# A change to a kernel

A Trainium2 kernel in raw Bass for eight cores. Each change is traced through the code before it is run; then its result is given, and at the end why.

## The inputs

From the reference program:

~~~python
kernel_name = 'mk_flamingo_gated_d1_seqx_r2_7ab65c'
~~~

The reference program's inputs, by name, type and shape, before any split over the cores:

~~~text
x: float32 [4, 1024, 512]
ctx_1024: float32 [4, 2048, 512]
mask_BxS2_ik0: int32 [4, 2048]
g_xattn: float32 [1]
g_ffn: float32 [1]
L0_xattn_Wq: float32 [512, 512]
L0_xattn_bq: float32 [512]
L0_xattn_Wk: float32 [512, 512]
L0_xattn_bk: float32 [512]
L0_xattn_Wv: float32 [512, 512]
L0_xattn_bv: float32 [512]
L0_ffn_m1: float32 [512, 64]
L0_ffn_m2: float32 [64, 32, 64]
L0_ffn_mb: float32 [32, 64]
L0_ffn_w1: float32 [512, 32, 64]
L0_ffn_w2: float32 [64, 32, 512]
L0_ffn_b2: float32 [512]
~~~

## The kernel

This version passes the check below. Parts that the changes do not touch are left out, as marked.

~~~python
from collections import namedtuple
from contextlib import ExitStack
from math import prod
import concourse.bass as bass
from concourse import mybir
F32 = mybir.dt.float32
F16 = mybir.dt.float16
I32 = mybir.dt.int32
ACT = mybir.ActivationFunctionType
ALU = mybir.AluOpType
AX_X = mybir.AxisListType.X
P = 128
B, SQ, SKV, D, H = 4, 1024, 2048, 512, 16
CORES = 8
W = D // H
SCALE = float(W) ** -0.5
MASKED = 10000.0
EPS = 1e-5
D1, D2 = 32, 64
DFF = D1 * D2
DL = 64
KT = D // P
FT = DFF // P
N = 512
BANKS = 8
HG = P // W
GROUPS = H // HG
CC = SKV // N
JT = SKV // P
ST = N // P
HALF = KT // 2
LN_STEPS = 10
HI0, HI1, LO, MASK_ROW, ONE_ROW, ROWS = 0, W, 2 * W, 3 * W, 3 * W + 1, 3 * W + 2
ITEMS = HG * ST * CC
assert N * CORES == B * SQ
def item_column(h, s, c):
    return (h * ST + s) * CC + c
def chunk_items(g, c):
    return [("max", g, c, h, s) for h in range(HG) for s in range(ST)]
LEAD = 2
SETS = [(c, g, s) for c, g in ((0, 0), (0, 1), (1, 0), (1, 1), (2, 0), (3, 0), (2, 1)) for s in range(ST)]
TURN_AFTER = SETS.index((CC - 1, 0, ST - 1))
LATER = chunk_items(1, CC - 1)
# ... lines 44 to 48 left out
def carve(arena, at, shape, dt):
    size = prod(shape) * (4 if dt in (F32, I32) else 2)
    view = arena[:, at // 2:(at + size) // 2]
    if dt != F16:
        view = view.bitcast(dt)
    names = "abcd"[:len(shape)]
    sizes = dict(zip(names, shape))
    return view.rearrange(f"p ({' '.join(names)}) -> p {' '.join(names)}", **sizes)
ARENA = 91136
AT_STAGE = {1: 0, 0: 8192, 2: 16384}
AT_W = {"k": 24576, "v": 32768, "q": 40960}
AT_SPILL, AT_PAIR_H, AT_PAIR_L = 49152, 57344, 65536
AT_OUT_H, AT_MASK, AT_ONES = 73728, 86016, 90112
AT_PROBS = {(0, 0): AT_STAGE[1], (0, 1): AT_W["k"], (1, 0): AT_W["v"], (1, 1): AT_PAIR_H}
AT_SUMS = (AT_PAIR_L, AT_OUT_H)
# ... lines 64 to 90 left out
def norm_root(act, n, small, sqrt_done, step):
    act.wait_ge(step, LN_STEPS * n + 4)
    act.activation(small[:, 1, :], small[:, 0, :], ACT.Sqrt).then_inc(sqrt_done, 1)
def pair_product(pe, out, left, right, tiles=range(KT), start=True, stop=True):
    for k in tiles:
        (lh, ll), (rh, rl) = left(k), right(k)
        pe.matmul(out, lh, rh, start=start and k == tiles[0], stop=False)
        pe.matmul(out, lh, rl, start=False, stop=False)
        last = pe.matmul(out, ll, rh, start=False, stop=stop and k == tiles[-1])
    return last
def project(nc, ctx, arena, ident, banks, x, ctxT, mask, WqT, WkT, WvT, bq, bk, stacks, V, maxima, neg_max, shift, shift_loaded, w1, w2,
            w_spilled, spill_stored, g_attn, g_ffn, gate):
    K, Q = stacks
    RING = 4
    STAGES = 3
    LOADS = ["k", "c0", "x", "q", "v", "c1", "c2", "c3"]
    load_of = {name: n for n, name in enumerate(LOADS)}
    SPLITS = ["k", "c0", "q", "v", "c1", "c2", "c3"]
    split_of = {name: n for n, name in enumerate(SPLITS)}
    PAIR = {"c0": 0, "x": 1, "c1": 1, "c2": 0, "c3": 1}
    STEPS = [("K", 0, m) for m in range(GROUPS)] + [("T", 0, k) for k in range(KT)]
# ... lines 112 to 115 left out
    def number(kind, c, at):
        return STEPS.index((kind, c, at))
    SPILL_RING = 4
    SPILL_COLS = DFF // 2
    SPILLS = 2 * KT * DFF // SPILL_COLS
    SPILL_F = SPILL_COLS // D
    OUT_RING = 4
    _first = number("K", 1, 1)
    SPILL_STEPS = [_first + (len(STEPS) - _first) * i // SPILLS for i in range(SPILLS)]
    C3_PIECE = sum(n < number("V", 1, ST - 1) for n in SPILL_STEPS)
    FIRST_SET = number("V", 0, 0)
    assert FIRST_SET + len(SETS) == len(STEPS)
    TURN_STEP = FIRST_SET + TURN_AFTER + 2
    two_step = [n for n, step in enumerate(STEPS) if step[0] != "V"]
    LOS = {n: i for i, n in enumerate(two_step)}
    def sb(name, shape, dt):
        return ctx.enter_context(nc.sbuf_tensor(name, shape, dt))
    def sem(name):
        return ctx.enter_context(nc.semaphore("p_" + name))
# ... lines 135 to 138 left out
    pair_l = carve(arena, AT_PAIR_L, (2, KT, N), F16)
    out_h = carve(arena, AT_OUT_H, (3, GROUPS, N), F16)
    out_l = V[:, 3 * ST:, :].rearrange("p j d -> p (j d)").bitcast(F16).rearrange("p (i g n) -> p i g n", i=2, g=GROUPS)
    mask_spread = V[:, 2 * ST:3 * ST, :].rearrange("p j d -> p (j d)").bitcast(I32)
# ... lines 143 to 181 left out
    HIGHS, LOWS = 16 * 2 * HG, 16 * HG
    ROW_DMAS = 2 + GROUPS
    SET_AT, LOWEST = 1, -3.0e38
    def wait_loaded(eng, name, half):
        n = load_of[name]
        eng.wait_ge(loaded[n % STAGES][half], 16 * (n // STAGES + 1))
    def hi_number(name, half):
        return 2 * half + split_of[name] if name in ("k", "c0") else 2 * split_of[name] + half
    def spill_place(n):
        return part(source(("c1", "c2")[n % SPILL_RING // 2]), n % 2)
    def spill_out(n):
        pair, half = (w_pair["q"], spill_pair)[n % OUT_RING // 2], n % 2
        return pair[:, :, half * HALF:(half + 1) * HALF, :]
    def part(tensor, half):
        return tensor[:, half * HALF:(half + 1) * HALF, :]
    def source(name):
        return stage[load_of[name] % STAGES]
    def split_to(name, pairs, w):
        return pairs[:, PAIR[name]] if name[0] == "c" else w[name]
    def hi_buffer(kind, c):
        return 2 if kind == "Q" else c % 2
    def lo_buffer(kind, c):
        turn = ["K0", "Q0", "K1", "K2", "K3"].index(f"{kind}{c}")
        return turn % 2, [None, None, low_stored["K0"], low_stored["Q0"], low_stored["K1"]][turn]
    def bank_of(n):
        return banks[:, RING + n % RING if STEPS[n][0] == "T" else n % RING, :]
    def sets_of(c):
        return [i for i, item in enumerate(SETS) if item[0] == c]
    def sync(sp):
        srcs = {"k": WkT, "v": WvT, "q": WqT}
        def load(name, halves=range(2)):
            n = load_of[name]
            for half in halves:
                to = part(stage[n % STAGES], half)
                if name == "x":
                    src = x[half * HALF * P:(half + 1) * HALF * P, :].rearrange("(s p) d -> p s d", p=P)
# ... lines 218 to 221 left out
                else:
                    src = srcs[name][half * HALF * P:(half + 1) * HALF * P, :].rearrange("(k p) o -> p k o", p=P)
                sp.dma_start(to, src).then_inc(loaded[n % STAGES][half], 16)
        def store(out, kind, c):
            sp.wait_ge(lo_done, LOS[number(kind, c, GROUPS - 1)] + 1)
            hi, lo = out_h[:, hi_buffer(kind, c)], out_l[:, lo_buffer(kind, c)[0]]
            low_at, high_at = (LO, (HI0, HI1)) if kind == "K" else (HI1, (HI0, LO))
            def rows(at, src, stored):
                for h in range(HG):
                    to = out[at:at + W, h, c] if kind == "K" else out[at:at + W, :, h, :]
                    sp.dma_start(to, src[h * W:(h + 1) * W]).then_inc(stored[f"{kind}{c}"], 16)
            rows(low_at, lo, low_stored)
            for at in high_at:
                rows(at, hi, high_stored)
        for half in range(2):
            load("k", [half])
# ... lines 238 to 245 left out
        sp.dma_start(mask_spread, mask[0:CC, :].rearrange("c n -> (c n)").partition_broadcast(P)).then_inc(spread_loaded, 16)
        for n, g in enumerate((g_attn, g_ffn)):
            sp.dma_start(gate[:, 0, n:n + 1], g.partition_broadcast(P)).then_inc(gates_loaded, 16)
        sp.wait_ge(bank_filled, number("T", 0, KT - 1) + 1)
# ... lines 250 to 266 left out
    def gpsimd(pool):
# ... lines 268 to 273 left out
        def split_lo_of(name):
            for half in range(2):
                pool.wait_ge(split_hi, hi_number(name, half) + 1)
                pool.tensor_tensor(part(split_to(name, pair_l, w_l), half), part(source(name), half),
                                   part(split_to(name, pair_h, w_h), half), ALU.subtract
                                   ).then_inc(split_lo[name], 1)
        def spill_load(n):
            m = n % (SPILLS // 2)
            if n < SPILLS // 2:
                src = w1[m // 2 * P:(m // 2 + 1) * P, m % 2 * SPILL_COLS:(m % 2 + 1) * SPILL_COLS].rearrange(
                    "p (f d) -> p f d", d=D)
            else:
                src = w2[m * SPILL_F * P:(m + 1) * SPILL_F * P, :].rearrange("(f p) d -> p f d", p=P)
            pool.dma_start(spill_place(n), src).then_inc(spill_loaded[n % SPILL_RING], 16)
        def spill_split(n):
            pool.wait_ge(spill_hi, n + 1)
            to = spill_out(n)
            pool.tensor_tensor(to[:, 1], spill_place(n), to[:, 0], ALU.subtract).then_inc(spill_lo, 1)
            pool.wait_ge(spill_lo, n + 1)
            pool.dma_start(w_spilled[n].rearrange("p i (f d) -> p i f d", d=D), to).then_inc(spill_stored[n % OUT_RING], 16)
            if n + SPILL_RING < SPILLS:
                spill_load(n + SPILL_RING)
        pool.wait_ge(ln_step, LN_STEPS)
        split_lo_of("q")
        split_lo_of("v")
        for i, name in enumerate(("c1", "c2")):
            split_lo_of(name)
            pool.wait_ge(split_lo[name], 2)
            spill_load(2 * i)
            spill_load(2 * i + 1)
        for n in range(SPILLS):
            if n == C3_PIECE:
                split_lo_of("c3")
            spill_split(n)
    def scalar(act):
        def split(name, halves=range(2)):
            if name == "c1":
                act.wait_ge(bank_filled, number("Q", 0, GROUPS - 1) + 1)
            elif name == "c2":
                act.wait_ge(bank_filled, number("V", 0, ST - 1) + 1)
            elif name == "c3":
                act.wait_ge(bank_filled, number("V", 1, ST - 1) + 1)
            for half in halves:
                wait_loaded(act, name, half)
                act.activation(part(split_to(name, pair_h, w_h), half), part(source(name), half), ACT.Copy
                               ).then_inc(split_hi, 1)
        def leave(n):
            kind, c, at = STEPS[n]
            bank = bank_of(n)
            if kind == "K" and c >= 2 and at == 0:
                act.wait_ge(high_stored[f"K{c - 2}"], HIGHS)
            if kind == "K" and c >= 2:
                act.wait_ge(set_filled, 2 * (sets_of(c - 2)[-1] + 1))
            act.wait_ge(bank_filled, n + 1)
            if kind == "V":
                if c == 2:
                    act.wait_ge(spread_ready, 1)
                if c == 3:
                    act.wait_ge(low_stored["K2"], LOWS)
                    act.wait_ge(low_stored["K3"], LOWS)
                act.activation(V[:, c * ST + at, :], bank, ACT.Copy).then_inc(values_out, 1)
                return
            if kind == "K":
                ins = act.activation(out_h[:, hi_buffer(kind, c), at, :], bank, ACT.Identity, bias=bk_f[:, at:at + 1])
            elif kind == "Q":
                if at == 0:
                    act.wait_ge(bias_ready, 1)
                ins = act.activation(out_h[:, hi_buffer(kind, c), at, :], bank, ACT.Identity, bias=bq_s[:, at:at + 1])
            else:
                ins = act.activation(pair_h[:, PAIR["x"], at, :], bank, ACT.Copy)
            ins.then_inc(hi_done, 1)
        def spill_hi_of(n):
            act.wait_ge(spill_loaded[n % SPILL_RING], 16 * (n // SPILL_RING + 1))
            if n >= OUT_RING:
                act.wait_ge(spill_stored[n % OUT_RING], 16 * (n // OUT_RING))
            act.activation(spill_out(n)[:, 0], spill_place(n), ACT.Copy).then_inc(spill_hi, 1)
        act.wait_ge(ident_ready, 1)
        act.activation(warm[:], ident[:, 0:1], ACT.Sqrt)
        for half in range(2):
            split("k", [half])
            split("c0", [half])
        norm_root(act, 0, small, sqrt_done, ln_step)
        split("q")
        act.wait_ge(consts_loaded, 16 * 2)
        for n, (kind, c, at) in enumerate(STEPS):
            leave(n)
            if (kind, at) == ("T", KT - 1):
                split("v")
            if (kind, at) == ("Q", GROUPS - 1):
                split("c1")
            if (kind, c, at) == ("V", 0, ST - 1):
                split("c2")
            if (kind, c, at) == ("V", 1, ST - 1):
                split("c3")
            if (kind, c, at) == ("K", 2, 0):
                act.wait_ge(gates_loaded, 16 * 2)
                act.activation(gate[:, 1, :], gate[:, 0, :], ACT.Tanh)
            if n in SPILL_STEPS:
                spill_hi_of(SPILL_STEPS.index(n))
    def vector(dve):
        def weight_lo(name, halves=range(2)):
            for half in halves:
                dve.wait_ge(split_hi, hi_number(name, half) + 1)
                dve.tensor_tensor(part(split_to(name, pair_l, w_l), half), part(source(name), half),
                                  part(split_to(name, pair_h, w_h), half), ALU.subtract).then_inc(split_lo[name], 1)
        def leave(n):
            kind, c, at = STEPS[n]
            bank = bank_of(n)
            if kind == "V":
                return
            if kind in "KQ" and at == 0:
                before = lo_buffer(kind, c)[1]
                if before is not None:
                    dve.wait_ge(before, LOWS)
            dve.wait_ge(hi_done, LOS[n] + 1)
            if kind == "T":
                ins = dve.tensor_tensor(pair_l[:, PAIR["x"], at, :], bank, pair_h[:, PAIR["x"], at, :], ALU.subtract)
            else:
                bias = bk_f if kind == "K" else bq_s
                ins = dve.scalar_tensor_tensor(out_l[:, lo_buffer(kind, c)[0], at, :], bank, bias[:, at:at + 1],
                                               out_h[:, hi_buffer(kind, c), at, :], ALU.add, ALU.subtract)
            ins.then_inc(lo_done, 1)
        def maximum(i, h):
            c, g, s = SETS[i]
            bank, column = banks[:, RING + h, :], item_column(h, s, c)
            if h == 0 or h == HG - 1:
                dve.wait_ge(set_filled, 2 * i + (1 if h == 0 else 2))
            dve.tensor_tensor_reduce(out=bank, in0=bank, in1=mask_b[:, c * N:(c + 1) * N], scale=1.0, scalar=LOWEST,
                                     op0=ALU.add, op1=ALU.max, accum_out=maxima[:, g, column:column + 1]
                                     ).then_inc(set_free, 1)
        def first_shift():
            dve.wait_ge(pads_ready, 1)
            dve.wait_ge(set_free, HG * (TURN_AFTER + 1))
            dve.tensor_reduce(neg_max[:, 0:HG * ST], maxima[:, 0, :].rearrange("p (r c) -> p r c", c=CC),
                              AX_X, ALU.max, negate=True).then_inc(neg_max_ready, 1)
        def turn():
            dve.wait_ge(turn_filled, 1)
            dve.tensor_copy(shift[:, 0, :], banks[0:HG * ST, RING, 0:P]).then_inc(turn_left, 1)
        def norm_rows():
            rows = source("x")
            for s in range(ST):
                wait_loaded(dve, "x", s // HALF)
                last = dve.bn_stats(stats[:, s, :], rows[:, s, :])
            last.then_inc(ln_step, 1)
            norm_statistics(dve, 0, moments, stats, small, ln_step)
            norm_scale(dve, 0, small, sqrt_done, ln_step, SCALE)
            dve.wait_ge(ln_step, 9)
            for s in range(ST):
                last = dve.tensor_scalar(rows[:, s, :], rows[:, s, :], moments[:, 2, s:s + 1], small[:, 4, s:s + 1],
                                         ALU.subtract, ALU.mult)
            last.then_inc(ln_step, 1)
        for half in range(2):
            weight_lo("k", [half])
            weight_lo("c0", [half])
        norm_rows()
        dve.wait_ge(consts_loaded, 16 * 2)
        dve.tensor_scalar(bq_s[:], bq_f[:], SCALE, None, ALU.mult).then_inc(bias_ready, 1)
        for n, (kind, c, at) in enumerate(STEPS):
            if n > 0:
                leave(n - 1)
            if (kind, at) == ("Q", 1):
                dve.wait_ge(spread_loaded, 16)
                dve.tensor_scalar(mask_b[:], mask_spread, MASKED, -MASKED, ALU.mult, ALU.add).then_inc(spread_ready, 1)
            if n == FIRST_SET:
                dve.wait_ge(spread_ready, 1)
            if n == TURN_STEP - 1:
                first_shift()
            if n == TURN_STEP:
                turn()
            if n >= FIRST_SET:
                for h in range(HG):
                    maximum(n - FIRST_SET, h)
        leave(len(STEPS) - 1)
    def tensor(pe):
        def weight(name, cols):
            return lambda k: (w_h[name][:, k, cols], w_l[name][:, k, cols])
        def moving(name, cols=slice(0, N)):
            return lambda k: (pair_h[:, PAIR[name], k, cols], pair_l[:, PAIR[name], k, cols])
        def leaving(n):
            if STEPS[n][0] == "V":
                pe.wait_ge(values_out, sum(step[0] == "V" for step in STEPS[:n + 1]))
            else:
                pe.wait_ge(lo_done, LOS[n] + 1)
        def step(n):
            kind, c, at = STEPS[n]
            bank = bank_of(n)
            cols = slice(at * P, (at + 1) * P)
            if kind == "T":
                if at == 0:
                    pe.wait_ge(ident_ready, 1)
                    pe.wait_ge(ln_step, LN_STEPS)
                for s in range(ST):
                    last = pe.transpose(bank[:, s * P:(s + 1) * P], source("x")[:, s, cols], ident[:])
                last.then_inc(bank_filled, 1)
                return
            leaving(n - RING)
            if kind == "V" and (c, at) == (0, 0):
                pe.wait_ge(split_lo["v"], 2)
            left, right = {"K": (weight("k", cols), moving(f"c{c}")),
                           "V": (moving(f"c{c}", cols), weight("v", slice(0, D)))}[kind]
            for k in range(KT):
                if kind == "K" and at == 0 and k % HALF == 0:
                    pe.wait_ge(split_lo[f"c{c}"], k // HALF + 1)
                last = pair_product(pe, bank, left, right, [k], start=(k == 0), stop=(k == KT - 1))
                if k == KT - 1:
                    last.then_inc(bank_filled, 1)
                if k == 0 and n == TURN_STEP:
                    turn()
                if k == SET_AT:
                    maxima_set(n - FIRST_SET)
        def queries():
            def products(w, lo, last):
                for m in range(GROUPS):
                    n = number("Q", 0, m)
                    cols = slice(m * P, (m + 1) * P)
                    if w is w_h and not lo:
                        pe.wait_ge(lo_done, LOS[number("K", 0, m)] + 1)
                    for k in range(KT):
                        if m == 0 and w is w_h:
                            pe.wait_ge(lo_done if lo else hi_done, LOS[number("T", 0, k)] + 1)
                        x = pair_l if lo else pair_h
                        ins = pe.matmul(bank_of(n), w["q"][:, k, cols], x[:, PAIR["x"], k, :],
                                        start=(w is w_h and not lo and k == 0), stop=(last and k == KT - 1))
                    if last:
                        ins.then_inc(bank_filled, 1)
            pe.wait_ge(split_hi, hi_number("q", 1) + 1)
            products(w_h, False, False)
            pe.wait_ge(split_lo["q"], 2)
            products(w_l, False, False)
            products(w_h, True, True)
        def first_keys():
            groups = [slice(m * P, (m + 1) * P) for m in range(GROUPS)]
            def products(w, pair, half, start=False):
                for m, cols in enumerate(groups):
                    for k in range(half * HALF, (half + 1) * HALF):
                        pe.matmul(banks[:, m, :], w["k"][:, k, cols], pair[:, PAIR["c0"], k, :],
                                  start=start and k == 0, stop=False)
            pe.wait_ge(split_hi, hi_number("c0", 0) + 1)
            products(w_h, pair_h, 0, True)
            pe.wait_ge(split_lo["k"], 1)
            products(w_l, pair_h, 0)
            pe.wait_ge(split_lo["c0"], 1)
            products(w_h, pair_l, 0)
            pe.wait_ge(split_lo["k"], 2)
            pe.wait_ge(split_lo["c0"], 2)
            for m, cols in enumerate(groups):
                pair_product(pe, banks[:, m, :], weight("k", cols), moving("c0"), range(HALF, KT), start=False
                             ).then_inc(bank_filled, 1)
        def maxima_set(i):
            c, g, s = SETS[i]
            pe.wait_ge(hi_done, LOS[number("K", c, g)] + 1)
            if c == 0 and s == 0:
                pe.wait_ge(hi_done, LOS[number("Q", 0, g)] + 1)
            if i == TURN_STEP - FIRST_SET:
                pe.wait_ge(turn_left, 1)
            for h in range(HG):
                if i > 0 and h == 0:
                    pe.wait_ge(set_free, HG * i - 1)
                if i > 0 and h == HG - 1:
                    pe.wait_ge(set_free, HG * i)
                rows = slice(h * W, (h + 1) * W)
                last = pe.matmul(banks[:, RING + h, :], out_h[rows, hi_buffer("Q", 0), g, s * P:(s + 1) * P],
                                 out_h[rows, hi_buffer("K", c), g, :], start=True, stop=True)
                if h >= HG - 2:
                    last.then_inc(set_filled, 1)
        def turn():
            pe.wait_ge(neg_max_ready, 1)
            pe.wait_ge(set_free, HG * (TURN_STEP - FIRST_SET - 1) + 1)
            pe.transpose(banks[:, RING, 0:P], neg_max[:], ident[:]).then_inc(turn_filled, 1)
        first_keys()
        for n in range(number("T", 0, 0), number("Q", 0, 0)):
            step(n)
        queries()
        for n in range(FIRST_SET, len(STEPS)):
            step(n)
    return Stage(sync, gpsimd, scalar, vector, tensor, {
        "bank_filled": bank_filled, "steps": len(STEPS), "values_out": values_out, "set_free": set_free,
        "rows_stored": rows_stored, "rows": 16 * ROW_DMAS, "high_stored": high_stored, "highs": HIGHS,
        "low_stored": low_stored, "lows": LOWS, "c3_split": split_lo["c3"]})
def attend(nc, ctx, arena, before, ident, banks, x, bv, stacks, V, maxima, neg_max, shift, shift_loaded, w_spilled, spill_stored,
           x_f, heads, den, gate, w1_h, w1_l, w2_h, w2_l, m1, m2, mb, m1_f, m1_h, m1_l, m2_f, m2_1, m2_2, m1_ready, m2_ready, bias_ready):
    K, Q = stacks
    PAIRS = JT // 2
    UNITS = GROUPS * PAIRS
    QUADS = UNITS // 2
    QUADS_OF = PAIRS // 2
    SCORES = 2 * HG
    SCORE_RING, SLOT_RING, SUM_BANK, O_BANK, DEN_BANK = 3, 2, 5, 6, 7
    SLOT_BANK = SCORE_RING
    LAST_RING = SCORE_RING + 1
    LAST_SCORE = SCORES * PAIRS * (GROUPS - 1)
    assert LAST_SCORE % SCORE_RING == 0
    SPREAD = PAIRS * (GROUPS - 1) - 1
    EVEN = len(LATER) - 1
    items_of = [list(range(EVEN * u // SPREAD, EVEN * (u + 1) // SPREAD)) if u < SPREAD else [] for u in range(UNITS)]
    items_of[SPREAD] = [EVEN]
    SHARE_AT, VALUES_AT = (2, 5), 2
    TURN_AT = HG
    ZERO_AT, HI_AT = UNITS - 7, UNITS - 4
    RESIDUAL_AT = (3, 5, 7, 9)
    M1_AT = (12, 8)
    BIAS_HI, BIAS_LO = 0, W
    def score_bank(n):
        return n % SCORE_RING if n < LAST_SCORE else (n - LAST_SCORE) % LAST_RING
    def sums_before(quad):
        return 3 * quad - (quad == QUADS)
    def pool_heads(g):
        return HG - 1 if g < GROUPS - 1 else HG // 2
    def sum_banks(g):
        return banks[:, SUM_BANK + 1 - (HG - pool_heads(g)):SUM_BANK + 1, :]
    def sb(name, shape, dt):
        return ctx.enter_context(nc.sbuf_tensor(name, shape, dt))
    def sem(name):
        return ctx.enter_context(nc.semaphore("a_" + name))
    probs = {at: carve(arena, AT_PROBS[at], (HG, N), F32) for at in AT_PROBS}
    quad_sum = [carve(arena, at, (HG, N), F32) for at in AT_SUMS]
    selector = carve(arena, AT_ONES, (GROUPS, W), F32)
    bv_f = carve(arena, AT_MASK + 2048, (D,), F32)
    mb_f = sb("mb_f", [P, DFF // P], F32)
    mb_h = sb("mb_h", [P, 2, DFF // P], F16)
    warm = sb("warm", [P, 1], F32)
    m1_loaded = sem("m1_loaded")
    m2_loaded = sem("m2_loaded")
    mb_loaded = sem("mb_loaded")
    mb_hi = sem("mb_hi")
    mb_lo = sem("mb_lo")
    m1_hi = sem("m1_hi")
    m2_zeros = sem("m2_zeros")
    m2_hi = sem("m2_hi")
    zeros_ready = sem("selector_zeros")
    selector_ready = sem("selector_ready")
    x_loaded = sem("x_loaded")
    bv_loaded = sem("bv_loaded")
    bv_scaled = sem("bv_scaled")
    slot_filled = sem("slot_filled")
    slot_free = sem("slot_free")
    neg_max_ready = sem("neg_max_ready")
    scores_ready = sem("scores_ready")
    exp_done = sem("exp_done")
    pv_done = sem("pv_done")
    pool_summed = sem("pool_summed")
    dve_summed = sem("dve_summed")
    sum_copied = sem("sum_copied")
    den_done = sem("den_done")
    den_copied = sem("den_copied")
    o_copied = sem("o_copied")
    w_loaded = sem("w_loaded")
    def slot_of(entry):
        return LATER.index(entry)
    def sync(sp):
        def load_shift(g):
            sp.wait_ge(slot_free, slot_of(("turn", g)) + 1)
            sp.dma_start(Q[ONE_ROW:ONE_ROW + 1, g].rearrange("o h t -> o (h t)"), shift[:, g, :]).then_inc(shift_loaded, 16)
        def load_weight(to, part, w, groups_done):
            if groups_done > 0:
                sp.wait_ge(exp_done, SCORES * PAIRS * groups_done)
            pieces, _, _, cols = w_spilled.shape
            to = to.rearrange("p k (m f) c -> p (k m) f c", f=cols // N)
            for f in range(cols // N):
                src = w_spilled[w * pieces // 2:(w + 1) * pieces // 2, :, part, f * N:(f + 1) * N]
                sp.dma_start(to[:, :, f, :], src.rearrange("n p c -> p n c")).then_inc(w_loaded, 16)
        sp.dma_start(mb_f[:], mb.rearrange("o (p c) -> (o p) c", p=P)).then_inc(mb_loaded, 16)
        sp.wait_ge(before["rows_stored"], before["rows"])
        sp.wait_ge(before["set_free"], HG * len(SETS))
        for name in ("Q0", "K3"):
            sp.wait_ge(before["high_stored"][name], before["highs"])
        sp.dma_start(bv_f[:], bv.partition_broadcast(P)).then_inc(bv_loaded, 16)
        for stored in spill_stored:
            sp.wait_ge(stored, 16 * w_spilled.shape[0] // len(spill_stored))
        sp.dma_start(x_f[:], x.rearrange("(s p) d -> p s d", p=P)).then_inc(x_loaded, 16)
        for at in (0, DL):
            sp.dma_start(m1_f[:, :, at:at + DL], m1.rearrange("(k p) l -> p k l", p=P)).then_inc(m1_loaded, 16)
        load_weight(w1_l, 1, 0, 0)
        load_shift(1)
        load_weight(w1_h, 0, 0, 1)
        load_shift(2)
        load_weight(w2_h, 0, 1, 2)
        load_shift(3)
        sp.wait_ge(exp_done, SCORES * PAIRS * (GROUPS - 1))
        for at in (0, DL):
            sp.dma_start(m2_f[at:at + DL, :], m2).then_inc(m2_loaded, 16)
        sp.wait_ge(m2_zeros, 1)
        sp.wait_ge(mb_lo, 1)
        for i, at in enumerate((BIAS_HI, BIAS_LO)):
            sp.dma_start(m2_2[at:at + 1, :], mb_h[:, i, :]).then_inc(bias_ready, 16)
        load_weight(w2_l, 1, 1, 3)
        sp.wait_ge(w_loaded, 16 * 8)
        sp.wait_ge(bias_ready, 16 * 2)
    def gpsimd(pool):
        pool.wait_ge(before["bank_filled"], before["steps"])
        pool.wait_ge(before["set_free"], HG * len(SETS))
        for name in ("K2", "K3"):
            pool.wait_ge(before["high_stored"][name], before["highs"])
        for quad in range(QUADS):
            total, own = quad_sum[quad % 2], pool_heads(quad // QUADS_OF)
            if quad >= 2:
                pool.wait_ge(den_done, quad - 1)
            pool.wait_ge(exp_done, SCORES * (2 * quad + 1))
            pool.tensor_tensor(total[:, 0:own], probs[0, 0][:, 0:own], probs[0, 1][:, 0:own], ALU.add
                               ).then_inc(pool_summed, 1)
            pool.wait_ge(exp_done, SCORES * (2 * quad + 1) + HG)
            pool.wait_ge(pool_summed, 3 * quad + 1)
            pool.tensor_tensor(total[:, 0:own], total[:, 0:own], probs[1, 0][:, 0:own], ALU.add
                               ).then_inc(pool_summed, 1)
            if quad < QUADS - 1:
                pool.wait_ge(exp_done, SCORES * (2 * quad + 2))
                pool.wait_ge(pool_summed, 3 * quad + 2)
                pool.tensor_tensor(total[:, 0:own], total[:, 0:own], probs[1, 1][:, 0:own], ALU.add
                                   ).then_inc(pool_summed, 1)
            if quad == RESIDUAL_AT[0] - 1:
                pool.wait_ge(bv_loaded, 16)
                pool.tensor_scalar(bv_f[:], bv_f[:], gate[:, 1, 0:1], None, ALU.mult).then_inc(bv_scaled, 1)
            if quad in RESIDUAL_AT:
                pool.wait_ge(x_loaded, 16)
                pool.wait_ge(bv_scaled, 1)
                rows = x_f[:, RESIDUAL_AT.index(quad), :]
                pool.tensor_tensor(rows, rows, bv_f[:], ALU.add)
            if quad == M1_AT[1]:
                pool.wait_ge(m1_hi, 1)
                pool.tensor_tensor(m1_l[:], m1_f[:], m1_h[:], ALU.subtract).then_inc(m1_ready, 1)
        pool.wait_ge(exp_done, SCORES * UNITS)
        pool.wait_ge(pool_summed, 3 * QUADS - 1)
        pool.wait_ge(m2_loaded, 16 * 2)
        pool.wait_ge(m2_hi, 1)
        rows = slice(DL, 2 * DL)
        by_n = lambda t: t[rows, :].rearrange("p (q n) -> p q n", n=N)
        pool.tensor_tensor(m2_1[rows], by_n(m2_f), by_n(m2_2), ALU.subtract).then_inc(m2_ready, 1)
    def scalar(act):
        def copy_o(g):
            act.wait_ge(pv_done, 2 * PAIRS * (g + 1))
            act.activation(heads[:, g, :], banks[:, O_BANK, :], ACT.Copy).then_inc(o_copied, 1)
        act.wait_ge(before["c3_split"], 2)
        for u in range(UNITS):
            quad = u // 2
            for q in range(SCORES):
                jj, h = divmod(q, HG)
                if h == 0 and u >= 2:
                    act.wait_ge(pv_done, 2 * (u - 2) + jj + 1)
                    act.wait_ge(pool_summed, 3 * (quad - 1) + (2 + jj if u % 2 else 1))
                    act.wait_ge(dve_summed, 2 * (u - 2) + jj + 1)
                act.wait_ge(scores_ready, SCORES * u + q + 1)
                act.activation(probs[u % 2, jj][:, h, :], banks[:, score_bank(SCORES * u + q), :], ACT.Exp
                               ).then_inc(exp_done, 1)
            if u == PAIRS:
                for stored in spill_stored:
                    act.wait_ge(stored, 16 * w_spilled.shape[0] // len(spill_stored))
            if u % PAIRS == 0 and u > 0:
                copy_o(u // PAIRS - 1)
# ... lines 722 to 733 left out
    def vector(dve):
        def slot(n):
            kind, g = LATER[n][:2]
            bank = banks[:, SLOT_BANK + n % SLOT_RING, :]
            dve.wait_ge(slot_filled, n + 1)
            if kind == "turn":
                dve.tensor_copy(shift[:, g, :], bank[0:HG * ST, 0:P]).then_inc(slot_free, 1)
                return
            _, _, c, h, s = LATER[n]
            column = item_column(h, s, c)
            dve.tensor_reduce(maxima[:, g, column:column + 1], bank, AX_X, ALU.max).then_inc(slot_free, 1)
            if LATER[n] == chunk_items(g, CC - 1)[-1]:
                dve.wait_ge(slot_free, n + 1)
                dve.tensor_reduce(neg_max[:, 0:HG * ST], maxima[:, g, :].rearrange("p (r c) -> p r c", c=CC),
                                  AX_X, ALU.max, negate=True).then_inc(neg_max_ready, 1)
        def add(u, jj):
            g, p = divmod(u, PAIRS)
            total, terms = sum_banks(g), probs[u % 2, jj][:, pool_heads(g):HG, :]
            dve.wait_ge(exp_done, SCORES * u + HG * (jj + 1))
            if p == 0 and jj == 0:
                if g > 0:
                    dve.wait_ge(sum_copied, g)
                dve.tensor_copy(total, terms).then_inc(dve_summed, 1)
                return
            dve.wait_ge(dve_summed, 2 * u + jj)
            dve.tensor_tensor(total, total, terms, ALU.add).then_inc(dve_summed, 1)
        def copy_sum(g):
            dve.wait_ge(dve_summed, 2 * PAIRS * (g + 1) - (g == GROUPS - 1))
            if g > 0:
                dve.wait_ge(den_done, QUADS_OF * g)
            dve.tensor_copy(quad_sum[g % 2][:, pool_heads(g):HG, :], sum_banks(g)).then_inc(sum_copied, 1)
        dve.wait_ge(before["rows_stored"], before["rows"])
        dve.memset(selector[:], 0.0).then_inc(zeros_ready, 1)
        dve.wait_ge(zeros_ready, 1)
        for g in range(GROUPS):
            dve.memset(selector[:, g, g:g + 1], 1.0).then_inc(selector_ready, 1)
        for u in range(UNITS):
            todo = items_of[u]
            shares = [min(at, len(todo) // 2 if jj == 0 else len(todo)) for jj, at in enumerate(SHARE_AT)]
            for at in range(len(todo) + 1):
                for jj in range(2):
# ... lines 775 to 790 left out
    def tensor(pe):
        def stacked(name):
            pe.wait_ge(before["high_stored"][name], before["highs"])
            pe.wait_ge(before["low_stored"][name], before["lows"])
        def by_columns(bank, left, right):
            for at in range(0, P, W):
                last = pe.matmul(bank[at:at + W], left(slice(at, at + W)), right, start=True, stop=True)
            return last
        def slot(n):
            kind, g = LATER[n][:2]
            bank = banks[:, SLOT_BANK + n % SLOT_RING, :]
            if n >= SLOT_RING:
                pe.wait_ge(slot_free, n - SLOT_RING + 1)
# ... lines 804 to 807 left out
            if kind == "turn":
                pe.wait_ge(neg_max_ready, g)
                pe.transpose(bank[:, 0:P], neg_max[:], ident[:]).then_inc(slot_filled, 1)
                return
            _, _, c, h, s = LATER[n]
            by_columns(bank, lambda cols: Q[0:ONE_ROW, g, h, s * P + cols.start:s * P + cols.stop], K[0:ONE_ROW, h, c, g, :]
                       ).then_inc(slot_filled, 1)
        def scores(u, q):
# ... lines 816 to 818 left out
            if n == 0:
                pe.wait_ge(before["rows_stored"], before["rows"])
                stacked("Q0")
            if g == 0 and q == 0 and j % ST == 0:
# ... lines 823 to 836 left out
        def values(u, jj):
            g, p = divmod(u, PAIRS)
            pe.wait_ge(exp_done, SCORES * u + HG * (jj + 1))
            if u == 0 and jj == 0:
                pe.wait_ge(before["values_out"], JT)
                pe.wait_ge(before["set_free"], HG * len(SETS))
            if p == 0 and jj == 0 and g > 0:
                pe.wait_ge(o_copied, g)
            for h in range(HG):
                last = pe.matmul(banks[h * W:(h + 1) * W, O_BANK, :], V[:, 2 * p + jj, g * P + h * W:g * P + (h + 1) * W],
                                 probs[u % 2, jj][:, h, :], start=(p == 0 and jj == 0), stop=(p == PAIRS - 1 and jj == 1))
            last.then_inc(pv_done, 1)
        def sum_keys(g, terms, heads_of, start, stop):
            for h in heads_of:
                last = pe.matmul(banks[h * W:(h + 1) * W, DEN_BANK, :], selector[:, g, :], terms[:, h, :],
                                 start=start, stop=stop)
            return last
        def denominators(quad):
            g = quad // QUADS_OF
            if quad == 0:
                pe.wait_ge(selector_ready, GROUPS)
            pe.wait_ge(pool_summed, sums_before(quad + 1))
            last = sum_keys(g, quad_sum[quad % 2], range(pool_heads(g)), quad == 0, False)
            if quad % QUADS_OF == QUADS_OF - 1:
                pe.wait_ge(sum_copied, g + 1)
                last = sum_keys(g, quad_sum[g % 2], range(pool_heads(g), HG), g == 0, False)
            last.then_inc(den_done, 1)
# ... lines 864 to 878 left out
        values(UNITS - 1, 1)
        sum_keys(GROUPS - 1, probs[1, 1], range(HG), False, True).then_inc(den_done, 1)
    return Stage(sync, gpsimd, scalar, vector, tensor, {
        "den_done": den_done, "sums": QUADS + 1, "den_copied": den_copied, "o_copied": o_copied, "w_loaded": w_loaded,
        "pv_done": pv_done, "values": 2 * UNITS, "pool_summed": pool_summed, "pool_sums": 3 * QUADS - 1, "sum_copied": sum_copied})
def ffn(nc, ctx, arena, before, ident, banks, stacks, V, x_f, heads, den, gate, m1_h, m1_l, m2_1, m2_2, m1_ready, m2_ready, bias_ready, b2,
        w1_h, w1_l, w2_h, w2_l, out):
    QT = DFF // N
    ITEMS = ST * QT
    GB = N // D2
    RT = N // P
    AT_XT, AT_LR, PREPS = 0, 1, 2
    PREP_BANK, Y_BANK = 7, 6
    MIDS, MID_BANK, BEHIND = 4, 2, 3
    TURN_BANK = MID_BANK
    TURNS, LAST = 4, ITEMS - 1
    DEN_BANK, WARM_TURNS, SPLIT_TURNS = [0] + [5] * (ST - 1), 32, 5
    ROWS_BANK = [PREP_BANK, 1]
    STEPS = 9
    HEADS_BANK = [PREP_BANK, 4] + [PREP_BANK] * (ST - 2)
    def sb(name, shape, dt):
        return ctx.enter_context(nc.sbuf_tensor(name, shape, dt))
    def sem(name):
        return ctx.enter_context(nc.semaphore("f_" + name))
# ... lines 903 to 905 left out
    K, Q = stacks
# ... lines 907 to 953 left out
    def part(tensor, half):
        return tensor[:, half * HALF:(half + 1) * HALF]
    def prep_number(s, kind):
        return PREPS * s + kind + 1
# ... lines 958 to 960 left out
        def store(s):
            sp.wait_ge(result_ready, s + 1)
            sp.dma_start(out[s * P:(s + 1) * P, :], result[:, s % 2, :]).then_inc(result_stored[s % 2], 16)
# ... lines 964 to 973 left out
    def gpsimd(pool):
        pool.wait_ge(m2_ready, 2)
        pool.wait_ge(b2_loaded, 16)
        pool.tensor_scalar(b2_g[:], b2_f[:], gate[:, 1, 1:2], None, ALU.mult).then_inc(b2_ready, 1)
        pool.wait_ge(b2_ready, 1)
        for s in range(ST):
            pool.wait_ge(w2_done, QT * s + 1)
            pool.wait_ge(ln_step, STEPS * (s + 1))
            pool.tensor_tensor(x1[:, s, :], x1[:, s, :], b2_g[:], ALU.add).then_inc(biased, 1)
    def scalar(act):
        def root(s):
            act.wait_ge(ln_step, STEPS * s + 3)
            act.activation(small[:, 3, s:s + 1], small[:, 2, s:s + 1], ACT.Sqrt, bias=eps[:]).then_inc(sqrt_done, 1)
        def xT_hi(s):
            act.wait_ge(prep_filled, prep_number(s, AT_XT) + 1)
            act.activation(xT_h[:, :, s * P:(s + 1) * P], banks[:, PREP_BANK, :].rearrange("p (k t) -> p k t", t=P), ACT.Copy
                           ).then_inc(prep_hi, 1)
        def first_hi():
            for half in range(2):
                act.wait_ge(prep_filled, half + 1)
                act.activation(part(xT_h, half)[:, :, 0:P], banks[:, ROWS_BANK[half], 0:HALF * P].rearrange("p (k t) -> p k t", t=P),
                               ACT.Copy).then_inc(prep_hi, 1)
        def lr_hi(s):
            act.wait_ge(prep_filled, prep_number(s, AT_LR) + 1)
            act.activation(lr_h[:, s * P:(s + 1) * P], banks[:, PREP_BANK, 0:P], ACT.Copy).then_inc(prep_hi, 1)
        def high(u):
            act.wait_ge(act_done, u + 1)
            if u >= 2:
                act.wait_ge(turned[(u - 2) % TURNS], 16 * ((u - 2) // TURNS + 1))
            act.activation(act_pair[:, u % 2, 0], act_f[:, u % 2, :], ACT.Relu).then_inc(high_done, 1)
        def high_last():
            act.wait_ge(last_turned, 1)
            act.wait_ge(w2_done, LAST - TURNS + 1)
            act.activation(aT[:, LAST % TURNS, 0:RT].rearrange("p f t -> p (f t)"), banks[:, TURN_BANK, :], ACT.Relu
                           ).then_inc(last_high, 1)
# ... lines 1009 to 1012 left out
        for u in range(ITEMS):
            s, q = divmod(u, QT)
            if u < LAST:
                high(u)
            if u == 0:
                root(1)
# ... lines 1019 to 1029 left out
    def vector(dve):
        def preset():
            dve.wait_ge(before["pv_done"], before["values"] - 3)
            dve.wait_ge(before["pool_summed"], before["pool_sums"])
            dve.memset(eps[:], EPS).then_inc(eps_ready, 1)
            dve.memset(lr_l[:], 1.0).then_inc(zeros_ready, 1)
            dve.memset(goes_on[:], 2.0).then_inc(zeros_ready, 1)
            dve.wait_ge(zeros_ready, 2)
            dve.memset(goes_on[:].rearrange("p (g d) -> p g d", d=D2)[:, :, 0:1], 0.0).then_inc(zeros_ready, 1)
        def denominators(tiles):
            dve.wait_ge(den_turned, tiles[-1] + 1)
            cols = slice(tiles[0] * H, (tiles[-1] + 1) * H)
            dve.reciprocal(scale[:, cols], banks[:, DEN_BANK[tiles[0]], cols]).then_inc(inverted, len(tiles))
        def scaled_heads(s):
            bank = banks[:, HEADS_BANK[s], :]
            dve.wait_ge(heads_turned, s + 1)
            dve.wait_ge(inverted, s + 1)
            dve.tensor_tensor(xn[:, s, :].rearrange("p (h w) -> p h w", w=W), bank.rearrange("p (h w) -> p h w", w=W),
                              scale[:, s * H:(s + 1) * H].unsqueeze(2).to_broadcast([P, H, W]), ALU.mult).then_inc(heads_left, 1)
        def residual(s):
            dve.wait_ge(heads_left, s + 1)
            dve.scalar_tensor_tensor(x1[:, s, :], xn[:, s, :], gate[:, 1, 0:1], x_f[:, s, :], ALU.mult, ALU.add).then_inc(x1_done, 1)
            dve.wait_ge(x1_done, s + 1)
            dve.bn_stats(stats[:, s, :], x1[:, s, :]).then_inc(ln_step, 1)
        def statistics(s):
            even_mean, even_sq, odd_mean, odd_sq = (stats[:, s, k:k + 1] for k in (1, 2, 4, 5))
            gap, sq, var, var_eps = (small[:, k, s:s + 1] for k in (0, 1, 2, 6))
            dve.wait_ge(ln_step, STEPS * s + 1)
            dve.tensor_scalar(gap, even_mean, odd_mean, 0.5, ALU.subtract, ALU.mult)
            dve.tensor_scalar(moments[:, 2, s:s + 1], even_mean, odd_mean, 0.5, ALU.add, ALU.mult)
            dve.tensor_scalar(sq, even_sq, odd_sq, 1.0 / D, ALU.add, ALU.mult).then_inc(ln_step, 1)
            dve.wait_ge(ln_step, STEPS * s + 2)
            dve.scalar_tensor_tensor(var, gap, gap, sq, ALU.mult, ALU.add).then_inc(ln_step, 1)
            dve.wait_ge(ln_step, STEPS * s + 3)
            dve.tensor_scalar(var_eps, var, EPS, None, ALU.add).then_inc(ln_step, 1)
# ... lines 1065 to 1076 left out
        def xT_lo(s):
            dve.wait_ge(prep_hi, prep_number(s, AT_XT) + 1)
            dve.tensor_tensor(xT_l[:, :, s * P:(s + 1) * P], banks[:, PREP_BANK, :].rearrange("p (k t) -> p k t", t=P),
                              xT_h[:, :, s * P:(s + 1) * P], ALU.subtract).then_inc(prep_free, 1)
        def first_lo():
            for half in range(2):
                dve.wait_ge(prep_hi, half + 1)
                dve.tensor_tensor(part(xT_l, half)[:, :, 0:P], banks[:, ROWS_BANK[half], 0:HALF * P].rearrange("p (k t) -> p k t", t=P),
                                  part(xT_h, half)[:, :, 0:P], ALU.subtract).then_inc(prep_free, 1)
        def lr_lo(s):
            dve.wait_ge(prep_hi, prep_number(s, AT_LR) + 1)
            rows = slice(DL, 2 * DL)
            dve.tensor_tensor(lr_l[rows, s * P:(s + 1) * P], banks[rows, PREP_BANK, 0:P], lr_h[rows, s * P:(s + 1) * P],
                              ALU.subtract).then_inc(prep_free, 1)
        def low(u):
            dve.wait_ge(high_done, u + 1)
            dve.scalar_tensor_tensor(act_pair[:, u % 2, 1], act_f[:, u % 2, :], 0.0, act_pair[:, u % 2, 0],
                                     ALU.max, ALU.subtract).then_inc(low_done, 1)
        def low_last():
            dve.wait_ge(last_high, 1)
            dve.scalar_tensor_tensor(aT[:, LAST % TURNS, RT:].rearrange("p f t -> p (f t)"), banks[:, TURN_BANK, :], 0.0,
                                     aT[:, LAST % TURNS, 0:RT].rearrange("p f t -> p (f t)"), ALU.max, ALU.subtract
                                     ).then_inc(last_low, 1)
        def finish(u):
            if u < 0 or u % QT != QT - 1:
                return
            s = u // QT
            dve.wait_ge(w2_done, u + 1)
            dve.wait_ge(biased, s + 1)
            if s >= 2:
                dve.wait_ge(result_stored[s % 2], 16 * (s // 2))
            dve.scalar_tensor_tensor(result[:, s % 2, :], banks[:, Y_BANK, :], gate[:, 1, 1:2], x1[:, s, :],
                                     ALU.mult, ALU.add).then_inc(result_ready, 1)
# ... lines 1110 to 1121 left out
        def activations(u):
            dve.wait_ge(mid_filled, u + 2)
            dve.wait_ge(count_done, u + 1)
            dve.scalar_tensor_tensor(act_f[:, u % 2, :], count[:, u % 2, :], 1.0, banks[:, MID_BANK + u % MIDS, :],
                                     ALU.is_equal, ALU.mult).then_inc(act_done, 1)
# ... lines 1127 to 1139 left out
        for u in range(ITEMS):
# ... lines 1141 to 1148 left out
            if u == 0:
                low(u)
                norm(1)
            if u + 1 < ITEMS:
# ... lines 1153 to 1155 left out
            if 0 < u < LAST:
                low(u)
            finish(u - BEHIND)
            if 0 < s < ST - 1:
# ... lines 1160 to 1170 left out
    def tensor(pe):
        bank = banks[:, PREP_BANK, :]
        def turn_den(s):
            pe.matmul(banks[:, DEN_BANK[s], s * H:(s + 1) * H], den[:, s * P:(s + 1) * P],
                      ident[:].rearrange("p (h w) -> p w h", w=W)[:, 0:GROUPS, :], start=True, stop=True
                      ).then_inc(den_turned, 1)
        def turn_heads(s):
            if s > 1:
                pe.wait_ge(prep_free, prep_number(s, 0))
            for g in range(GROUPS):
                last = pe.transpose(banks[:, HEADS_BANK[s], g * P:(g + 1) * P], heads[:, g, s * P:(s + 1) * P], ident[:])
            last.then_inc(heads_turned, 1)
        def turn_rows(s):
            pe.wait_ge(heads_left, s + 1)
            if s > 0:
                pe.wait_ge(prep_free, prep_number(s, AT_XT))
            pe.wait_ge(ln_step, STEPS * (s + 1))
            for k in range(KT):
                to = banks[:, ROWS_BANK[k // HALF], k % HALF * P:(k % HALF + 1) * P] if s == 0 else bank[:, k * P:(k + 1) * P]
                last = pe.transpose(to, xn[:, s, k * P:(k + 1) * P], ident[:])
                if k == KT - 1 or (s == 0 and k == HALF - 1):
                    last.then_inc(prep_filled, 1)
        def controller(s):
            rows = slice(s * P, (s + 1) * P)
            for half in range(2):
                pe.wait_ge(prep_free, half + 1 if s == 0 else prep_number(s, AT_LR))
                last = pair_product(pe, bank[:, 0:P], lambda k: (m1_h[:, k, :], m1_l[:, k, :]),
                                    lambda k: (xT_h[:, k, rows], xT_l[:, k, rows]), range(half * HALF, (half + 1) * HALF),
                                    start=half == 0, stop=half == 1)
            last.then_inc(prep_filled, 1)
        def logits(u):
            s, q = divmod(u, QT)
            rows, cols = slice(s * P, (s + 1) * P), slice(q * N, (q + 1) * N)
            if q == 0:
                pe.wait_ge(prep_free, prep_number(s, AT_LR) + 1)
            if u >= 2:
                pe.wait_ge(is_peak_done, u - 1)
            pe.matmul(banks[:, u % 2, :], lr_h[:, rows], m2_1[:, q, :], start=True, stop=False)
            pe.matmul(banks[:, u % 2, :], lr_l[:, rows], m2_2[:, cols], start=False, stop=True).then_inc(logits_filled, 1)
        def first(u, tiles=range(KT)):
            s, q = divmod(u, QT)
            rows = slice(s * P, (s + 1) * P)
            if u >= MIDS and tiles[0] == 0:
                pe.wait_ge(act_done, u - MIDS + 1)
            if u == HEADS_BANK[1] - MID_BANK:
                pe.wait_ge(heads_left, 2)
            pair_product(pe, banks[:, MID_BANK + u % MIDS, :], lambda k: (xT_h[:, k, rows], xT_l[:, k, rows]),
                         lambda k: (w1_h[:, k, q, :], w1_l[:, k, q, :]), tiles, start=(tiles[0] == 0), stop=(tiles[-1] == KT - 1)
                         ).then_inc(mid_filled, 1)
        def turn_last():
            pe.wait_ge(act_done, LAST + 1)
            for a in range(RT):
                last = pe.transpose(banks[:, TURN_BANK, a * P:(a + 1) * P], act_f[:, LAST % 2, a * P:(a + 1) * P], ident[:])
            last.then_inc(last_turned, 1)
        def second(u):
# ... lines 1226 to 1232 left out
            if q == 0 and s > 0:
                pe.wait_ge(result_ready, s)
            pair_product(pe, banks[:, Y_BANK, :], lambda a: (aT[:, u % TURNS, a, :], aT[:, u % TURNS, RT + a, :]),
                         lambda a: (w2_h[:, q, a, :], w2_l[:, q, a, :]), range(RT),
                         start=(q == 0), stop=(q == QT - 1)).then_inc(w2_done, 1)
# ... lines 1238 to 1281 left out
def build(nc, x, ctxT, mask, g_attn, g_ffn, WqT, bq, WkT, bk, WvT, bv, m1, m2, mb, w1, w2, b2, out):
    with ExitStack() as ctx:
        def sb(name, shape, dt):
            return ctx.enter_context(nc.sbuf_tensor(name, shape, dt))
        ident = sb("ident", [P, P], F32)
        banks = ctx.enter_context(nc.psum_tensor("banks", [P, BANKS, N], F32))
        shift_loaded = ctx.enter_context(nc.semaphore("shift_loaded"))
        K = sb("K_stack", [P, HG, CC, GROUPS, N], F16)
        Q = sb("Q_stack", [P, GROUPS, HG, N], F16)
        V = sb("V", [P, JT, D], F32)
# ... lines 1292 to 1294 left out
        w_spilled = nc.dram_tensor("w_spilled", (2 * KT * 2, P, 2, DFF // 2), F16).ap()
        spill_stored = [ctx.enter_context(nc.semaphore(f"spill_stored{i}")) for i in range(4)]
        gate = sb("gate", [P, 2, 2], F32)
        arena = sb("arena", [P, ARENA // 2], F16)
# ... lines 1299 to 1309 left out
        m1_ready, m2_ready, bias_ready = (ctx.enter_context(nc.semaphore(name)) for name in ("m1_ready", "m2_ready", "bias_ready"))
# ... lines 1311 to 1319 left out
            def _(sp):
                projected.sync(sp)
                attended.sync(sp)
                fed.sync(sp)
            @block.gpsimd
            def _(pool):
                projected.gpsimd(pool)
                attended.gpsimd(pool)
                fed.gpsimd(pool)
            @block.scalar
            def _(act):
                projected.scalar(act)
                attended.scalar(act)
                fed.scalar(act)
            @block.vector
            def _(dve):
                projected.vector(dve)
                attended.vector(dve)
                fed.vector(dve)
            @block.tensor
            def _(pe):
                projected.tensor(pe)
                attended.tensor(pe)
                fed.tensor(pe)
def kernel(x, ctx_1024, mask_BxS2_ik0, g_xattn, g_ffn, L0_xattn_Wq, L0_xattn_bq, L0_xattn_Wk, L0_xattn_bk,
# ... lines 1345 to 1366 left out
    order = ["x", "ctxT", "mask", "g_attn", "g_ffn", "WqT", "bq", "WkT", "bk", "WvT", "bv", "m1", "m2", "mb", "w1", "w2", "b2"]
    rows = a(x).reshape(CORES, N, D)
    ctxT = a(ctx_1024).transpose(0, 2, 1)
    masks = a(mask_BxS2_ik0)[:, None, :].repeat(H, axis=1).reshape(B, H * CC, N)
    per_core = []
    for core in range(CORES):
        own = {"x": rows[core], "ctxT": ctxT[core * B // CORES], "mask": masks[core * B // CORES], **shared}
        per_core.append({f"in_{name}": _np.ascontiguousarray(own[name]) for name in order})
    nc = _bacc.Bacc("TRN2", target_bir_lowering=False, num_devices=1)
    args = [nc.dram_tensor(f"in_{name}", per_core[0][f"in_{name}"].shape, _mybir.dt.from_np(per_core[0][f"in_{name}"].dtype),
                           kind="ExternalInput").ap() for name in order]
    out = nc.dram_tensor("out_x", (N, D), _mybir.dt.float32, kind="ExternalOutput").ap()
# ... lines 1379 to 1382 left out
~~~

## The check

Each version is built for the chip and then run in the instruction-level simulator with its race detector on. The run must end, and the outputs must be finite and agree with the reference within bounds. A version can fail by a data race, a semaphore race, a deadlock, NaN or inf, wrong values, a read of memory that it has not written, or a refusal by the build. The simulator fills memory that was never written with NaN and refuses most reads of bytes that still belong to an earlier tile.

## Change 1, to the kernel above

~~~diff
--- before.py
+++ after.py
@@ -474,7 +474,11 @@
             for k in range(KT):
                 if kind == "K" and at == 0 and k % HALF == 0:
                     pe.wait_ge(split_lo[f"c{c}"], k // HALF + 1)
-                last = pair_product(pe, bank, left, right, [k], start=(k == 0), stop=(k == KT - 1))
+                (w_high, w_low), (high, low) = left(k), right(k)
+                for i, (w, to) in enumerate(((w_high, high), (w_low, high), (w_high, low))):
+                    for at in range(0, P, W):
+                        last = pe.matmul(bank[at:at + W], w[:, at:at + W], to, start=(k == 0 and i == 0),
+                                         stop=(k == KT - 1 and i == 2))
                 if k == KT - 1:
                     last.then_inc(bank_filled, 1)
                 if k == 0 and n == TURN_STEP:
@@ -532,8 +536,10 @@
                 if i > 0 and h == HG - 1:
                     pe.wait_ge(set_free, HG * i)
                 rows = slice(h * W, (h + 1) * W)
-                last = pe.matmul(banks[:, RING + h, :], out_h[rows, hi_buffer("Q", 0), g, s * P:(s + 1) * P],
-                                 out_h[rows, hi_buffer("K", c), g, :], start=True, stop=True)
+                for at in range(0, P, W):
+                    last = pe.matmul(banks[at:at + W, RING + h, :],
+                                     out_h[rows, hi_buffer("Q", 0), g, s * P + at:s * P + at + W],
+                                     out_h[rows, hi_buffer("K", c), g, :], start=True, stop=True)
                 if h >= HG - 2:
                     last.then_inc(set_filled, 1)
         def turn():
~~~

### Trace

1. Diff by hunk.
 - `step(n)`, K and V products: each of the three [128 x 128] stationary products per k becomes four 32-column matmuls into `bank[at:at+W]`, `bank_of(n)` being banks 0-3. Operands are `w_h`/`w_l` and `pair_h`/`pair_l`; `bank_filled` hangs on `last`. New local names: `w_high, w_low, high, low, i, w, to`, and a loop variable `at`.
 - `maxima_set(i)`: each head's matmul into `banks[:, RING + h, :]` becomes four, on partitions `at:at+W` of banks 4-7; `set_filled` stays on the last one for h = 2 and h = 3.

2. Shapes and legality, hunk 1. For K, `left(k)` gives `w_h["k"][:, k, cols]`, 128 x 128; the slices are [128, 32] at 0, 32, 64, 96. The moving operand is [128, 512] F16, and the output is [32, 512] F32, one bank. For V the stationary side is a 128-column slice of the chunk and the moving side is `w["v"]` over 512 columns. Output starts 0/32/64/96 are the column tile positions. Legal.

3. Does a later `start` clear another tile's partial sum? `start` holds only for k = 0, i = 0, once per `at`. The Trainium skill's PSUM page gives the cleared region as the bank times the 32-partition quadrants written, so the start at partition 32 leaves 0-31 alone. At k = 0: four starts, then eight adds; k = 3, i = 2 ends each quadrant. Twelve terms per quadrant, as before.

4. Does one increment on the `at = 96` matmul cover the other three? The TensorE page says matmuls start and complete in program order, so `bank_filled` and `set_filled` still mean a full bank. Closed.

5. Hunk 2, row tiles. Head h contracts partitions 32h..32h+31 and writes only bank 4+h. The four new tiles of one head share a row tile and differ in column; different row tiles stay in different banks. The stationary slice `s*P + at : s*P + at + W` ends at 512 for s = 3, at = 96: in bounds. The `set_free` waits at h = 0 and h = 3 remain ahead of the column loop. No collision.

6. What does the loop variable `at` replace? `step` begins with `kind, c, at = STEPS[n]`. The condition inside the k loop is `if kind == "K" and at == 0 and k % HALF == 0: pe.wait_ge(split_lo[f"c{c}"], k // HALF + 1)`. The new `for at in range(0, P, W)` is in the same function scope. `cols` was sliced earlier and the V test `(c, at) == (0, 0)` also precedes the loop, so both are unaffected.
 Trip for ("K", 1, 0):
 - k = 0: at = 0, wait `split_lo["c1"] >= 1`; the loop leaves at = 96.
 - k = 1: k % 2 is 1, no wait in either version.
 - k = 2: the old code waited for 2; now at = 96, so the wait is not emitted.
 - k = 3: none. The same happens for K2 and K3. Steps with nonzero `at` never waited.

7. Does another wait order half 1 of c1? Its low part is written by `split_lo_of("c1")` on the Pool queue: half 0 increments to 1, then half 1 writes `pair_l[:, 1, 2:4, :]` and increments to 2. PE at k = 2 reads `pair_l[:, 1, 2, :]` as `low`.
 PE's waits in this step up to there: `lo_done` or `values_out` for step n-4, `hi_done`, `set_free`, and the first `split_lo`. `values_out` comes from ACT after `split("c1")`, so it covers `pair_h` half 1. ACT awaits nothing derived from Pool's second half by then: `spill_hi_of(0)` comes after `leave` of ("K", 1, 1), at `_first`. DVE's `lo_done` and `set_free` depend on ACT and PE. `turn` adds only DVE waits. Nothing carries Pool's half-1 completion to PE.

8. Effect: the Pool write and the PE read of `pair_l[:, 1, 2:4, :]` are unordered. Those bytes held x's low part, written by DVE in the T steps, so the bytes would be stale and finite rather than unwritten. First_keys handles c0 with its own waits and is intact. No deadlock follows from dropping a wait.

9. In `maxima_set`, `at` is not used elsewhere, and `step` reads its own `at`; that hunk is harmless. The omitted lines near `STEPS` list the order; the asserted count 16 V + 12 K = 28 fits `len(SETS)`.

10. Ranking: the column tiling itself holds. The shadowed `at` drops the wait for 2 at k = 2 of K1, K2 and K3, leaving a Pool write against a PE read, first at K1. Wrong values would be only a consequence of timing; the race detector should report the unordered pair first.

Verdict before the run: it fails with a data race (chance of passing: 4 in 100).

### Result

The version failed with a data race.

~~~text
RaceCondition: Single-core race (core 0)
READ(arena) without proper synchronization with prior op WRITE(arena) which is Pool instruction #15, but this READ is only synchronized with Pool instructions through #14.
Prior Instruction I-266 :  PL TensorTensor wait:S[p_split_hi]>=10 out=[dt.float16@arena_set+35840:[[45568, 128], [1, 1024]]] in=[dt.float32@arena_set+5120:[[22784, 128], [1, 1024]], dt.float16@arena_set+31744:[[45568, 128], [1, 1024]]] op=AluOpType.subtract  update:S[p_split_lo_c1]++1
Current Instruction I-3076 :  PE Matmult out=[dt.float32@banks_set:[[4096, 32], [1, 512]]] in=[dt.float16@arena_set+35840:[[45568, 128], [1, 512]], dt.float16@arena_set+13312:[[45568, 128], [1, 32]]] start_tensor_calc=False stop_tensor_calc=False tile_size=(128, 32) tile_position=(0, 0) 
~~~

## Trying a fix

Steps 6 and 7 already found this fault. Pool #15, I-266, writes half 1 of `pair_l[:, 1]` (bytes 35840 on: tiles k = 2, 3); I-3076 is the PE read at k = 2, column tile 0, of K1. The new loop's `at` shadows the step's, so the wait for 2 on `p_split_lo_c1` is never emitted.

~~~diff
--- before.py
+++ after.py
@@ -477,6 +477,6 @@
                 (w_high, w_low), (high, low) = left(k), right(k)
                 for i, (w, to) in enumerate(((w_high, high), (w_low, high), (w_high, low))):
-                    for at in range(0, P, W):
-                        last = pe.matmul(bank[at:at + W], w[:, at:at + W], to, start=(k == 0 and i == 0),
+                    for col in range(0, P, W):
+                        last = pe.matmul(bank[col:col + W], w[:, col:col + W], to, start=(k == 0 and i == 0),
                                          stop=(k == KT - 1 and i == 2))
                 if k == KT - 1:
~~~

With the column index named `col`, `at` stays the step's group, so K1, K2 and K3 again wait for 2 at k = 2 before reading half 1. No name `col` is used elsewhere in `step`, and the tiling itself is unchanged. The remaining risk is a second fault that the race hid: the column-tiled products, the per-quadrant starts, or the row-and-column tiles in `maxima_set`. Steps 3 to 5 hold for these, so a pass is likely. Chance of passing: 92 in 100.

The patched version passed the check.

The run confirms the rename: no race is left and the check passes; the patched version was not run on a chip. It cures the fault, restores only the waits dropped in K1, K2 and K3, and keeps both column-tiled hunks, which passed together and were not tested alone. The try's "bytes 35840 on" is false: the number counts F16 elements, and the byte offset is 71680. No other printed place needs mending.

## Why change 1 failed

The deciding rule comes from the code: `split_lo[f"c{c}"]` reaches 1 when half 0 of the low part is written and 2 when half 1 is, so tiles k = 2 and 3 need a wait for 2. Before the change, the group-0 step emitted it at k = 2, and later groups followed in PE's queue. The Trainium skill's overview of the architecture says that engines run in parallel and synchronize only through semaphores. On a chip PE could read x's old low part from those bytes and give wrong K values (not run).

The trace in hindsight. The forecasts before both runs were right: the first version failed by the cause that step 6 decided, and the patched version passed. Step 7 found no other path for c1, and the failing result settles K1.

Step 10's "leaving a Pool write against a PE read" for K2 and K3 goes beyond step 7, which checked only c1. For c2, Pool waits for `split_lo[name]` 2 before `spill_load(2)`, and ACT's `spill_hi_of(2)` waits for that load. That chain likely orders K2, but the step order it depends on is left out, and neither chunk was reported. Step 9's harmless `at` in `maxima_set` also stands in the patched version.

To carry over. When a change adds a loop inside a Python function that emits instructions, check whether its variable reuses a name that a later condition or index reads, and work that condition or index out again on every later trip to see which waits are still emitted.
